# A change to a kernel

A Trainium2 kernel in raw Bass. Each change is traced through the code before it is run; then its result is given, and at the end why.

## The inputs

The reference program's inputs, by name, type and shape:

~~~text
x: float32 [32, 112, 256]
ctx_1024: float32 [32, 375, 256]
mask_1xSxS2_ff0: float32 [1, 112, 375]
g_xattn: float32 [1]
g_ffn: float32 [1]
L0_xattn_kernel_q: float32 [1, 1, 256, 256]
L0_xattn_kernel_k: float32 [1, 1, 256, 256]
L0_xattn_kernel_v: float32 [1, 1, 256, 256]
L0_xattn_bias_q: float32 [256]
L0_xattn_bias_k: float32 [256]
L0_xattn_bias_v: float32 [256]
L0_ffn_q_w: float32 [256, 256]
L0_ffn_q_b: float32 [256]
L0_ffn_k_w: float32 [256, 128]
L0_ffn_k_b: float32 [128]
L0_ffn_v_w: float32 [256, 128]
L0_ffn_v_b: float32 [128]
L0_ffn_o_w: float32 [256, 256]
L0_ffn_o_b: float32 [256]
L0_ffn_router_w: float32 [256, 8]
L0_ffn_router_b: float32 [8]
L0_ffn_w1: float32 [8, 256, 512]
L0_ffn_b1: float32 [8, 512]
L0_ffn_w2: float32 [8, 512, 256]
L0_ffn_b2: float32 [8, 256]
~~~

## The kernel

This version passes the check below. Parts that the changes do not touch are left out, as marked.

~~~python
from contextlib import ExitStack
import concourse.bass as bass
from concourse import mybir
ALU = mybir.AluOpType
ACT = mybir.ActivationFunctionType
AX = mybir.AxisListType
F32 = mybir.dt.float32
BF16 = mybir.dt.bfloat16
U32 = mybir.dt.uint32
I32 = mybir.dt.int32
B, S, D = 32, 112, 256
S2 = 375
KP, KC = 125, 3
DC = D // 128
H, KPH = 16, 8
LAT = H * KPH
STRIPS, SH = 4, 4
E, F = 8, 512
FC = F // 128
T = B * S
TILE = 128
# ... lines 22 to 24 left out
ROW = D + 4
EPS = 1e-5
C_ID = 0
# ... lines 28 to 31 left out
C_P = C_BASE + E
C_TOK = C_P + 1
C_J = C_TOK + B
C_K = C_J + NT
C_N = C_K + T // TILE
# ... lines 37 to 51 left out
def flamingo_block(nc, A, out):
    with ExitStack() as ctx:
# ... lines 54 to 57 left out
        def sem(name):
            return ctx.enter_context(nc.semaphore(name))
        rows_d = nc.dram_tensor("rows_d", (E * CAP, ROW), F32, kind="Internal").ap()
        y_d = nc.dram_tensor("y_d", (2 * T, D), F32, kind="Internal").ap()
        con = sb("con", [128, C_N])
# ... lines 63 to 67 left out
        bk = sb("bk", [128, DC])
# ... lines 69 to 76 left out
        ow = sb("ow", [128, D])
        ob = sb("ob", [128, DC])
        ob_row = sb("ob_row", [S, D])
        rw = sb("rw", [128, DC, E])
        rb = sb("rb", [S, E])
# ... lines 82 to 88 left out
        tri = sb("tri", [S, 128], BF16)
        one = sb("one", [S, 128], BF16)
        eps = sb("eps", [S, 1])
        half = sb("half", [S, 1])
        ident = con[:, C_ID:C_ID + 128]
        desc = con[0:S, C_DESC:C_DESC + E]
        xb = sb("xb", [S, B, D])
        ctx_in = sb("ctx_in", [KP, 2, KC, D])
        ctxT = sb("ctxT", [128, 2, DC, S2])
        kpT = sb("kpT", [128, 2, DC, S2])
        vp_all = sb("vp", [128, 2, KC, D])
        vp = vp_all[0:KP, :, :, :]
        xn = sb("xn", [S, 2, D])
        xnT = sb("xnT", [128, 2, DC, S])
        qpT = sb("qpT", [128, 2, DC, S])
        lgT = sb("lgT", [KP, 2, KC, S])
        att = sb("att", [S, 2, D])
        stats = sb("stats", [S, 2, 6])
        mv = sb("mv", [S, 2, 2])
        vare = sb("vare", [S, 2, 1])
        rstd = sb("rstd", [S, 2, 1])
# ... lines 110 to 113 left out
        hs = sb("hs", [S, 2, D])
        hsT = sb("hsT", [128, 2, DC, S])
        qx = sb("qx", [128, 2, SH, S])
        kT = sb("kT", [128, 2, S])
        vx = sb("vx", [S, 2, H, KPH + 1])
        mx = sb("mx", [S, 2, H])
        pT_all = sb("pT", [128, 2, H, S])
        probs = pT_all[0:S, 0, :, :]
        pT = pT_all[0:S, 1, :, :]
# ... lines 123 to 129 left out
        rden = sb("rden", [S, 2, H])
        ao = sb("ao", [S, 2, H, KPH])
        aoT = sb("aoT", [128, 2, S])
        mlaT = sb("mlaT", [128, 2, DC, S])
        row = sb("row", [S, 2, ROW])
        lg = sb("lg", [S, 2, E])
# ... lines 136 to 145 left out
        oh1 = sb("oh1", [S, 2, E])
        oh2 = sb("oh2", [S, 2, E])
# ... lines 148 to 150 left out
        oh = sb("oh", [S, 2, E], BF16)
        place = sb("place", [S, 2, E])
        pick1 = sb("pick1", [S, 2, E])
        pick2 = sb("pick2", [S, 2, E])
        slotf = sb("slotf", [S, 2, 2])
        slots = sb("slots", [S, 2, 2], U32)
        run = sb("run", [128, 2, E])
# ... lines 158 to 194 left out
        yin = [ctxT[0:S, :, :, :].rearrange("p a b c -> p (a b c)"), kpT[0:S, :, :, :].rearrange("p a b c -> p (a b c)")]
        pa = pb("pa", [128, 2, 512])
        ps = pb("ps", [128, 2, 512])
        pt = pb("pt", [128, 2, 512])
        pm = [pb("pm0", [128, 512]), pb("pm1", [128, 512])]
        s_con = sem("s_con")
        s_w = sem("s_w")
        s_xin = [sem("s_xin0"), sem("s_xin1")]
        s_ctx = [sem("s_ctx0"), sem("s_ctx1")]
        s_setup = sem("s_setup")
        s_bv = sem("s_bv")
        s_tanh = sem("s_tanh")
# ... lines 207 to 214 stand in the diff
        s_kpT = sem("s_kpT")
        s_vpa = sem("s_vpa")
        s_vpb = sem("s_vpb")
        s_vp_a = sem("s_vp_a")
        s_vp_b = sem("s_vp_b")
# ... lines 220 to 222 left out
        s_rstd = sem("s_rstd")
        s_xn = sem("s_xn")
# ... lines 225 to 227 left out
        s_qpT = sem("s_qpT")
        s_sc = sem("s_sc")
        s_lgT = sem("s_lgT")
        s_out = sem("s_out")
        s_att = sem("s_att")
# ... lines 233 to 239 left out
        s_hsT = sem("s_hsT")
        s_hsT_sb = sem("s_hsT_sb")
# ... lines 242 to 244 left out
        s_vx = sem("s_vx")
        s_s0 = sem("s_s0")
        s_s1 = sem("s_s1")
        s_max0 = sem("s_max0")
        s_max1 = sem("s_max1")
        s_sub0 = sem("s_sub0")
        s_sub1 = sem("s_sub1")
        s_T0 = sem("s_T0")
        s_T1 = sem("s_T1")
        s_pT0 = sem("s_pT0")
        s_pT1 = sem("s_pT1")
        s_exp0 = sem("s_exp0")
        s_exp1 = sem("s_exp1")
        s_av = sem("s_av")
        s_rden = sem("s_rden")
        s_ao = sem("s_ao")
        s_aoT = sem("s_aoT")
        s_aoT_sb = sem("s_aoT_sb")
        s_mla = sem("s_mla")
        s_mlaT = sem("s_mlaT")
        s_row = sem("s_row")
        s_tok = sem("s_tok")
        s_rt = sem("s_rt")
        s_lg = sem("s_lg")
# ... lines 269 to 284 left out
        s_oh = sem("s_oh")
        s_prefix = sem("s_prefix")
        s_run = sem("s_run")
        s_place = sem("s_place")
        s_pick = sem("s_pick")
        s_slotf = sem("s_slotf")
        s_slots = sem("s_slots")
        s_scat = [sem("s_scat0"), sem("s_scat1")]
# ... lines 293 to 329 left out
        s_ysum = sem("s_ysum")
        s_out_d = sem("s_out_d")
        s_started = sem("s_started")
        def pos(n):
            return max(n, 0) if isinstance(n, int) else n
# ... lines 335 to 340 stand in the diff
                return lambda lag: 0 <= i - lag < B
            lo, hi = LAST + 2, B - 2
            for i in range(-1, lo):
                iteration(i, i % 2, live(i))
            with eng.Fori(lo, hi - 1, 2) as i:
                iteration(i, 0, lambda lag: True)
                iteration(i + 1, 1, lambda lag: True)
            for i in range(hi, B + LAST):
# ... lines 349 to 360 left out
        def _(sp):
            nc.sync.dma_start(con[:], A["con"]).then_inc(s_con, 16)
            loads = [
                (wk, A["wk"].rearrange("(c p) n -> p c n", p=128)), (wv, A["wv"].rearrange("(c p) n -> p c n", p=128)),
                (wq, A["wq"].rearrange("(c p) n -> p c n", p=128)),
                (bk, A["bk"]), (bq, A["bq"]), (gates, A["gates"]), (maskT, A["maskT"]),
# ... lines 367 to 369 left out
                (fq_b, A["q_b"]), (fk_b, A["k_b"]), (fv_b, A["v_b"]), (ow, A["o_w"][0:LAT, :]), (ob, A["ob"]),
                (ob_row, A["o_b"].partition_broadcast(S)), (rw, A["router_w"].rearrange("(c p) n -> p c n", p=128)),
                (rb, A["router_b"].partition_broadcast(S)),
# ... lines 373 to 392 left out
            for e in range(E):
                r = sp.value_load(zidx[0:1, e:e + 1], min_val=e * CAP, max_val=e * CAP + T)
                nc.sync.dma_start(rows_d[bass.ds(r, TILE), :], zrow[:]).then_inc(s_pad, 16)
            sp.wait_ge(s_table, 2)
            for u in range(2):
                sp.wait_ge(s_scat[u], 16 * B)
            sp.wait_ge(s_pad, 16 * E)
            def load_tile(t, u):
                if not (isinstance(t, int) and t < 4):
                    sp.wait_ge(s_xtT, t - 3)
                    sp.wait_ge(s_dst, t - 3)
                r = sp.value_load(table_r[0:1, t:t + 1] if isinstance(t, int) else table_r[0:1, bass.ds(t, 1)],
                                  min_val=0, max_val=(E - 1) * CAP + T)
                nc.sync.dma_start(xt[:, u, :], rows_d[bass.ds(r, TILE), :]).then_inc(s_xt[u], 16)
# ... lines 407 to 413 left out
            for g in range(B // 2):
                sp.wait_ge(s_ysum, pos(g - 1))
# ... lines 416 to 418 left out
            sp.wait_ge(s_out_d, 16 * (B // 2))
        @block.tensor
        def _(pe):
            mm = nc.tensor.matmul
            pe.wait_ge(s_bv, 8)
            pe.wait_ge(s_setup, SETUP)
            pe.wait_ge(s_con, 16)
            pe.wait_ge(s_w, 16 * N_LOADS)
# ... lines 427 to 441 stand in the diff
                                                   probs[:, 8 * half_ + h, :], ident[0:S, 0:S])
                    return last
                if live(3):
# ... lines 445 to 465 stand in the diff
                    for d in range(DC):
                        last = mm(pa[:, m, 0:S2], wk[:, d, m * 128:(m + 1) * 128], ctxT[:, u(0), d, :],
# ... lines 468 to 482 stand in the diff
                    for d in range(DC):
                        last = mm(pm[0][0:S, 2 * S:2 * S + LAT], hsT[:, u(2), d, :], fv[:, d, :],
                                  start=d == 0, stop=d == DC - 1)
                    last.then_inc(s_qkv, 1)
                if live(3):
                    pe.wait_ge(s_exp1, b(3) + 1)
                    pe.wait_ge(s_pT0, b(3) + 1)
# ... lines 490 to 517 stand in the diff
                        pe.wait_ge(s_vx, b(2) + 1)
                    else:
                        pe.wait_ge(s_qpT, pos(i))
                    for m in range(DC):
                        for d in range(DC):
                            last = mm(pm[0][:, m * S:(m + 1) * S], wq[:, d, m * 128:(m + 1) * 128], xnT[:, u(0), d, :],
                                      start=d == 0, stop=d == DC - 1)
                    last.then_inc(s_qp, 1)
                if live(1):
                    pe.wait_ge(s_kpT, b(1) + 1)
                    pe.wait_ge(s_qpT, b(1) + 1)
# ... lines 529 to 570 stand in the diff
                        mm(o, one[0:32, 0:KP], bv_sum2[:], start=True, stop=False)
                        for d in range(DC):
                            last = mm(o, ctxT[:, u(0), d, c * KP:(c + 1) * KP], wv[:, d, :],
                                      start=False, stop=d == DC - 1)
                    return last
# ... lines 576 to 604 stand in the diff
            pe.wait_ge(s_run, B)
            def expert(t):
                return pe.value_load(table_e[0:1, t:t + 1] if isinstance(t, int) else table_e[0:1, bass.ds(t, 1)],
                                     min_val=0, max_val=E - 1)
            def tiles(t, par, live):
                v, v1 = par % 2, (par + 1) % 2
                if live(t):
                    e = expert(t)
                    pe.wait_ge(s_xtT_sb, t + 1)
                    pe.wait_ge(s_hb, pos(t - 1))
                    for d in range(DC):
                        last = mm(pa[:, v, :], xtT[:, v, d, :], w1[:, bass.ds(e, 1), d, :].rearrange("p o f -> p (o f)"),
                                  start=d == 0, stop=d == DC - 1)
                    last.then_inc(s_h1, 1)
                if live(t + 1):
                    q1 = (par + 1) % 4
                    pe.wait_ge(s_xt[q1], 4 * (t + 1 - q1) + 16)
                    pe.wait_ge(s_xtT_sb, pos(t))
                    for d in range(DC):
                        last = nc.tensor.transpose(pm[v1][:, d * TILE:(d + 1) * TILE],
                                                   xt[:, q1, d * 128:(d + 1) * 128], ident)
                    last.then_inc(s_xtT, 1)
                if live(t - 2):
                    e2 = expert(t - 2)
                    pe.wait_ge(s_hT_sb, pos(t - 1))
                    pe.wait_ge(s_yb, pos(t - 3))
                    for f in range(FC):
                        last = mm(pt[:, v, 0:D], hT[:, v, f, :], w2[:, bass.ds(e2, 1), f, :].rearrange("p o f -> p (o f)"),
                                  start=f == 0, stop=f == FC - 1)
                    last.then_inc(s_h2, 1)
                if live(t - 1):
                    pe.wait_ge(s_hg, pos(t))
                    pe.wait_ge(s_hT_sb, pos(t - 2))
                    for f in range(FC):
                        last = nc.tensor.transpose(ps[:, v1, f * TILE:(f + 1) * TILE], hg[:, v1, f * 128:(f + 1) * 128],
                                                   ident)
                    last.then_inc(s_hT, 1)
            tile_pipeline(pe, tiles)
        @block.scalar
        def _(act):
            a = nc.scalar.activation
            act.wait_ge(s_w, 16 * N_LOADS)
            a(tanh_g[:], gates[:], ACT.Tanh).then_inc(s_tanh, 1)
            act.wait_ge(s_setup, SETUP)
            def iteration(i, par, live):
                u = lambda lag: (par - lag) % 2
# ... lines 651 to 657 stand in the diff
                    nc.scalar.dma_start(b1[:].rearrange("p e f -> p (e f)"), A["b1"].partition_broadcast(128)).then_inc(s_experts, 16)
                    nc.scalar.dma_start(b2[:].rearrange("p e f -> p (e f)"), A["b2"].partition_broadcast(128)).then_inc(s_experts, 16)
                if live(3):
                    act.wait_ge(s_T0, b(3) + 1)
                    act.wait_ge(s_av, pos(b(3)))
# ... lines 663 to 674 stand in the diff
                    act.wait_ge(s_qx, b(2) + 1)
                    a(vx[:, u(2), :, 0:KPH], pm[0][0:S, 2 * S:2 * S + LAT].rearrange("p (h d) -> p h d", h=H),
                      ACT.Copy).then_inc(s_vx, 1)
                if live(3):
                    act.wait_ge(s_T1, b(3) + 1)
                    a(pT[:, 8:16, :].rearrange("p (g j) s -> p g (j s)", g=2), pt[0:S, :, 0:SH * S], ACT.Copy)\
                        .then_inc(s_pT1, 1)
                if live(0):
                    act.wait_ge(s_kpb, i + 1)
                    a(kpT[:, u(0), 1, :], pa[:, 1, 0:S2], ACT.Relu, bias=bk[:, 1:2]).then_inc(s_kpT, 1)
                    act.wait_ge(s_qp, i + 1)
                    for m in range(DC):
                        last = a(qpT[:, u(0), m, :], pm[0][:, m * S:(m + 1) * S], ACT.Relu, bias=bq16[:, m:m + 1],
                                 scale=float(D) ** -0.5)
                    last.then_inc(s_qpT, 1)
# ... lines 690 to 717 stand in the diff
                if live(t):
                    act.wait_ge(s_hb, t + 1)
                    act.wait_ge(s_hT, pos(t - 1))
                    a(hg[:, v, :], hb[:, v, :], ACT.Gelu).then_inc(s_hg, 1)
                if live(t - 1):
                    act.wait_ge(s_hT, pos(t))
                    act.wait_ge(s_h2, pos(t - 2))
                    a(hT[:, v1, :, :].rearrange("p f s -> p (f s)"), ps[:, v1, :], ACT.Copy).then_inc(s_hT_sb, 1)
            tile_pipeline(act, tiles)
            for g in range(B // 2):
                act.wait_ge(s_ysum, g + 1)
                nc.scalar.dma_start(out[2 * g:2 * g + 2].rearrange("b p n -> p b n"), xb[:, 2 * g:2 * g + 2, :])\
                    .then_inc(s_out_d, 16)
        @block.vector
        def _(dve):
            v = nc.vector
            v.memset(vx[:], 1.0).then_inc(s_setup, 1)
            v.memset(one[:], 1.0).then_inc(s_setup, 1)
# ... lines 736 to 740 left out
            v.tensor_copy(tri[:], con[0:S, C_TRI:C_TRI + 128]).then_inc(s_setup, 1)
            v.tensor_copy(run[:, 1, :], con[:, C_BASE:C_BASE + E]).then_inc(s_setup, 1)
            dve.wait_ge(s_w, 16 * N_LOADS)
            v.tensor_copy(fq[:].rearrange("p c (h k) -> p c h k", h=H),
                          fq_raw.rearrange("p c (h k) -> p c h k", k=D // H)[:, :, :, 0:KPH]).then_inc(s_setup, 1)
            v.tensor_scalar(bq16[:], bq[:], float(D) ** -0.5, None, ALU.mult).then_inc(s_setup, 1)
            v.tensor_copy(bv_parts[0], bv).then_inc(s_bv, 1)
            dve.wait_ge(s_bv, 1)
            v.tensor_tensor(bv_rest[0], bv, bv_parts[0], ALU.subtract).then_inc(s_bv, 1)
            v.tensor_scalar(bv_sum[0], bv_parts[0], con[0:32, 0:1], None, ALU.mult).then_inc(s_bv, 1)
# ... lines 751 to 753 left out
            v.tensor_tensor(bv_rest[1], bv_rest[0], bv_parts[1], ALU.subtract).then_inc(s_bv, 1)
            v.scalar_tensor_tensor(out=bv_sum[1], in0=bv_parts[1], scalar=con[0:32, 1:2], in1=bv_sum[0],
                                   op0=ALU.mult, op1=ALU.add).then_inc(s_bv, 1)
# ... lines 757 to 759 left out
            v.scalar_tensor_tensor(out=bv_sum[2], in0=bv_parts[2], scalar=con[0:32, 2:3], in1=bv_sum[1],
                                   op0=ALU.mult, op1=ALU.add).then_inc(s_bv, 1)
            dve.wait_ge(s_tanh, 1)
            v.tensor_scalar(moe_g[:], tanh_g[:, 1:2], 0.3, None, ALU.mult).then_inc(s_moeg, 1)
            dve.wait_ge(s_setup, SETUP - 1)
            dve.wait_ge(s_moeg, 1)
            v.memset(zrow[:, D + 1:D + 2], float(2 * T)).then_inc(s_setup, 1)
            def at(t, b):
                return t[:, b:b + 1, :] if isinstance(b, int) else t[:, bass.ds(b, 1), :]
            def flat(ap):
                return ap.rearrange("p o n -> p (o n)")
# ... lines 771 to 788 stand in the diff
                    dve.wait_ge(s_rz, b(4) + 1)
                    v.tensor_scalar(pr[:, w, :], pe_[:, w, :], rz[:, w, :], None, ALU.mult).then_inc(s_pr, 1)
                    dve.wait_ge(s_pr, b(4) + 1)
                    v.tensor_reduce(m1[:, w, :], pr[:, w, :], AX.X, ALU.max).then_inc(s_m1, 1)
                    dve.wait_ge(s_m1, b(4) + 1)
                    v.scalar_tensor_tensor(out=k1[:, w, :], in0=pr[:, w, :], scalar=m1[:, w, :], in1=desc,
                                               op0=ALU.is_equal, op1=ALU.mult).then_inc(s_k1, 1)
                    dve.wait_ge(s_k1, b(4) + 1)
                    v.tensor_reduce(row[:, w, D:D + 1], k1[:, w, :], AX.X, ALU.max).then_inc(s_x1, 1)
                if live(2):
                    dve.wait_ge(s_qkv, b(2) + 1)
                    dve.wait_ge(s_kT, b(2) + 1)
                    v.scalar_tensor_tensor(
                        out=qx[:, u(2), :, :], in0=pm[0][:, 0:S].unsqueeze(1).broadcast_to([128, SH, S]),
                        scalar=fq_b[:, 0:1], in1=con[:, C_SELQ:C_SELQ + SH].unsqueeze(2).broadcast_to([128, SH, S]),
                        op0=ALU.add, op1=ALU.mult).then_inc(s_qx, 1)
                if live(4):
                    dve.wait_ge(s_x1, b(4) + 1)
                    v.tensor_scalar(oh1[:, w, :], desc, row[:, w, D:D + 1], None, ALU.is_equal).then_inc(s_oh1, 1)
                if live(0):
                    dve.wait_ge(s_xnT, i + 1)
                    v.tensor_copy(xnT[:, u(0), :, :].rearrange("p c s -> p (c s)"), pm[1][:, 0:DC * S]).then_inc(s_xnT_sb, 1)
                if live(4):
                    dve.wait_ge(s_oh1, b(4) + 1)
                    v.scalar_tensor_tensor(out=pr2[:, w, :], in0=oh1[:, w, :], scalar=-2.0, in1=pr[:, w, :],
                                               op0=ALU.mult, op1=ALU.add).then_inc(s_pr2, 1)
                    dve.wait_ge(s_pr2, b(4) + 1)
                    v.tensor_reduce(m2[:, w, :], pr2[:, w, :], AX.X, ALU.max).then_inc(s_m2, 1)
                    dve.wait_ge(s_m2, b(4) + 1)
                    v.scalar_tensor_tensor(out=k2[:, w, :], in0=pr2[:, w, :], scalar=m2[:, w, :], in1=desc,
                                               op0=ALU.is_equal, op1=ALU.mult).then_inc(s_k2, 1)
                    dve.wait_ge(s_k2, b(4) + 1)
                    v.tensor_reduce(xo2[:, w, :], k2[:, w, :], AX.X, ALU.max).then_inc(s_x2e, 1)
                if live(2):
                    dve.wait_ge(s_s0, b(2) + 1)
                    v.tensor_reduce(mx[:, u(2), 0:8], ps[0:S, :, 0:SH * S].rearrange("p g (j t) -> p g j t", j=SH),
                                    AX.X, ALU.max).then_inc(s_max0, 1)
                    dve.wait_ge(s_max0, b(2) + 1)
                    dve.wait_ge(s_T0, pos(b(2)))
                    v.tensor_tensor(probs[:, 0:8, :].rearrange("p (g j) t -> p g j t", g=2),
                                    ps[0:S, :, 0:SH * S].rearrange("p g (j t) -> p g j t", j=SH),
                                    mx[:, u(2), 0:8].rearrange("p (g j) -> p g j", g=2).unsqueeze(3)
                                    .broadcast_to([S, 2, SH, S]), ALU.subtract).then_inc(s_sub0, 1)
                if live(1):
                    dve.wait_ge(s_sc, b(1) + 1)
                    v.scalar_tensor_tensor(out=lgT[:, u(1), :, :].rearrange("p c s -> p (c s)"),
                                               in0=pm[1][0:KP, 0:KC * S], scalar=0.0,
                                               in1=maskT[:].rearrange("p c s -> p (c s)"),
                                               op0=ALU.max, op1=ALU.add).then_inc(s_lgT, 1)
                if live(4):
                    dve.wait_ge(s_x2e, b(4) + 1)
                    v.tensor_scalar(oh2[:, w, :], desc, xo2[:, w, :], None, ALU.is_equal).then_inc(s_oh2, 1)
                    v.tensor_scalar(dsum[:, w, :], m1[:, w, :], m2[:, w, :], 1e-8, ALU.add, ALU.add).then_inc(s_dsum, 1)
                    dve.wait_ge(s_dsum, b(4) + 1)
                    v.reciprocal(rdsum[:, w, :], dsum[:, w, :]).then_inc(s_rdsum, 1)
                    dve.wait_ge(s_oh2, b(4) + 1)
                    v.tensor_tensor(oh[:, w, :], oh1[:, w, :], oh2[:, w, :], ALU.add).then_inc(s_oh, 1)
                    dve.wait_ge(s_rdsum, b(4) + 1)
                    v.tensor_scalar(row[:, w, D + 2:D + 3], m1[:, w, :], rdsum[:, w, :], moe_g[0:S, :], ALU.mult, ALU.mult)
                    v.tensor_scalar(row[:, w, D + 3:D + 4], m2[:, w, :], rdsum[:, w, :], moe_g[0:S, :],
                                        ALU.mult, ALU.mult).then_inc(s_meta, 1)
                if live(-1):
                    n0 = held(dve, 8 * (i + 1 - u(-1)) + 16)
                    dve.wait_ge(s_started, 1)
                    dve.wait_ge(s_xin[u(-1)], n0)
                    v.bn_stats(stats[:, u(-1), :], flat(at(xb, i + 1))).then_inc(s_stats, 1)
                    n0 = held(dve, i + 2)
# ... lines 856 to 892 stand in the diff
                                           in1=flat(at(xb, b(1))), op0=ALU.mult, op1=ALU.add).then_inc(s_x2, 1)
                    n0 = held(dve, b(1) + 1)
                    dve.wait_ge(s_started, 1)
                    dve.wait_ge(s_x2, n0)
                    v.bn_stats(stats2[:, u(1), :], flat(at(xb, b(1)))).then_inc(s_stats2, 1)
                    n0 = held(dve, b(1) + 1)
# ... lines 899 to 924 stand in the diff
            v.tensor_copy(zidx[:], end[0:1, :]).then_inc(s_zidx, 1)
            v.tensor_tensor(cnt[:], end, con[:, C_BASE:C_BASE + E], ALU.subtract).then_inc(s_cnt, 1)
            dve.wait_ge(s_cnt, 1)
            v.tensor_tensor(cnt_k, cnt[:].unsqueeze(2).broadcast_to([128, E, T // TILE]),
                                con[:, C_K:C_N].unsqueeze(1).broadcast_to([128, E, T // TILE]), ALU.is_gt).then_inc(s_cntk, 1)
            dve.wait_ge(s_cntk, 1)
            v.tensor_reduce(ntile[:], cnt_k, AX.X, ALU.add).then_inc(s_ntile, 1)
            dve.wait_ge(s_ntile, 1)
            v.tensor_tensor_scan(ends[:], ones8[:], ntile[:], 0.0, ALU.mult, ALU.add).then_inc(s_ends, 1)
            dve.wait_ge(s_ends, 1)
            J = con[:, C_J:C_J + NT]
            ends_b = ends[:].unsqueeze(1).broadcast_to([128, NT, E])
            v.tensor_tensor(ge, J.unsqueeze(2).broadcast_to([128, NT, E]), ends_b, ALU.is_ge).then_inc(s_ge, 1)
            dve.wait_ge(s_ge, 1)
            v.tensor_reduce(tile_e[:], ge, AX.X, ALU.add).then_inc(s_te, 1)
            v.tensor_tensor(gc, ge, ends_b, ALU.mult).then_inc(s_gc, 1)
            dve.wait_ge(s_gc, 1)
            v.tensor_reduce(tile_s[:], gc, AX.X, ALU.max).then_inc(s_ts, 1)
            dve.wait_ge(s_te, 1)
            v.tensor_scalar(tile_v[:], tile_e[:], float(E) - 0.5, None, ALU.is_lt).then_inc(s_tv, 1)
            dve.wait_ge(s_ts, 1)
            v.tensor_tensor(tile_k[:], J, tile_s[:], ALU.subtract).then_inc(s_tk, 1)
            dve.wait_ge(s_tv, 1)
            v.tensor_tensor(tile_ev[:], tile_e[:], tile_v[:], ALU.mult).then_inc(s_tev, 1)
            dve.wait_ge(s_tk, 1)
            dve.wait_ge(s_tev, 1)
            v.tensor_scalar(tile_er[:], tile_e[:], float(CAP), None, ALU.mult).then_inc(s_ter, 1)
            v.tensor_scalar(tile_d[:], tile_ev[:], -1.0, float(E), ALU.mult, ALU.add).then_inc(s_td, 1)
            v.tensor_copy(table_e[:], tile_ev[0:1, :]).then_inc(s_table, 1)
            dve.wait_ge(s_ter, 1)
            v.scalar_tensor_tensor(out=tile_r[:], in0=tile_k[:], scalar=float(TILE), in1=tile_er[:],
# ... lines 956 to 1075 left out
~~~

## The check

Each version is built for the chip and then run in the instruction-level simulator with its race detector on. The run must end, and the outputs must be finite and agree with the reference within bounds. A version can fail by a data race, a semaphore race, a deadlock, NaN or inf, wrong values, a read of memory that it has not written, or a refusal by the build. The simulator fills memory that was never written with NaN and refuses most reads of bytes that still belong to an earlier tile. The race detector takes semaphore waits and drains, with what follows from them, as order. Queue order serves between TensorE's matmuls and transposes, except in the row-tile case below; on another engine it does not order a compute instruction's write after an earlier compute instruction's read, whatever the distance. It also counts as data races, when nothing orders them, two engines on one PSUM bank and 32-partition quadrant, reads included; two matmuls from different row tiles of one tiling mode into one bank and quadrant; and two Pool instructions in which different Q7 cores both read or both write the same 16 partitions, the cores being counted from each operand's start partition. A wait on an engine's compute instruction covers its earlier compute instructions. Most reads of SBUF or PSUM bytes last written under another tensor's name are refused, padding included.

## Change 1, to the kernel above

~~~diff
--- before.py
+++ after.py
@@ -207,8 +207,7 @@
         s_moeg = sem("s_moeg")
         s_experts = sem("s_experts")
         s_ctxT = sem("s_ctxT")
-        s_ctxT_v = sem("s_ctxT_v")
-        s_ctxT_a = sem("s_ctxT_a")
+        s_ctxT_sb = sem("s_ctxT_sb")
         s_kpa = sem("s_kpa")
         s_kpb = sem("s_kpb")
         s_kpT0 = sem("s_kpT0")
@@ -335,6 +334,7 @@
         def held(eng, n):
             return n if isinstance(n, int) else eng.to_reg(n)
         LAST = 4
+        P_EXP = SH * S
         SETUP = 10
         def pipeline(eng, iteration):
             def live(i):
@@ -427,15 +427,6 @@
             def iteration(i, par, live):
                 u = lambda lag: (par - lag) % 2
                 b = lambda lag: i - lag
-                if live(0):
-                    pe.wait_ge(s_vp_b, pos(i))
-                    pe.wait_ge(s_vp_a, pos(i))
-                    pe.wait_ge(s_ctx[u(0)], 8 * (i - u(0) + 2))
-                    for d in range(DC):
-                        for c in range(KC):
-                            last = nc.tensor.transpose(pa[:, d, c * KP:(c + 1) * KP],
-                                                       ctx_in[:, u(0), c, d * 128:(d + 1) * 128], ident[0:KP, 0:KP])
-                    last.then_inc(s_ctxT, 1)
                 def keys_on_partitions(half_):
                     for h in range(8):
                         last = nc.tensor.transpose(pt[0:S, h // SH, (h % SH) * S:(h % SH + 1) * S],
@@ -445,21 +436,34 @@
                     pe.wait_ge(s_exp0, b(3) + 1)
                     pe.wait_ge(s_pT1, pos(b(3)))
                     keys_on_partitions(0).then_inc(s_T0, 1)
-                if live(4):
-                    pe.wait_ge(s_mlaT, b(4) + 1)
+                if live(0):
+                    pe.wait_ge(s_vp_b, pos(i))
+                    pe.wait_ge(s_vp_a, pos(i))
+                    pe.wait_ge(s_ctx[u(0)], 8 * (i - u(0) + 2))
+                    for d in range(DC):
+                        for c in range(KC):
+                            last = nc.tensor.transpose(pa[:, d, c * KP:(c + 1) * KP],
+                                                       ctx_in[:, u(0), c, d * 128:(d + 1) * 128], ident[0:KP, 0:KP])
+                    last.then_inc(s_ctxT, 1)
+                if live(4):
                     pe.wait_ge(s_aoT_sb, b(4) + 1)
-                    for d in range(DC):
-                        last = mm(pm[0][0:S, 0:E], mlaT[:, u(4), d, :], rw[:, d, :], start=d == 0, stop=d == DC - 1)
-                    last.then_inc(s_rt, 1)
+                    if live(2):
+                        pe.wait_ge(s_att, b(2) + 1)
+                    else:
+                        pe.wait_ge(s_lg, b(4))
+                    mm(pm[1][0:S, 0:D], aoT[:, u(4), :], ow[:, :], start=True, stop=True)
+                    for m in range(DC):
+                        last = mm(pm[1][:, D + m * S:D + (m + 1) * S], ow[:, m * 128:(m + 1) * 128], aoT[:, u(4), :],
+                                  start=True, stop=True)
+                    last.then_inc(s_mla, 1)
                 if live(2):
                     pe.wait_ge(s_hs, b(2) + 1)
                     if live(4):
-                        pe.wait_ge(s_mlaT, b(4) + 1)
-                        pe.wait_ge(s_row, b(4) + 1)
+                        pe.wait_ge(s_aoT_sb, b(4) + 1)
                     else:
-                        pe.wait_ge(s_att, b(2) + 1)
+                        pe.wait_ge(s_qpT, pos(i))
                     for d in range(DC):
-                        last = nc.tensor.transpose(pm[1][:, d * S:(d + 1) * S], hs[:, u(2), d * 128:(d + 1) * 128],
+                        last = nc.tensor.transpose(pm[0][:, d * S:(d + 1) * S], hs[:, u(2), d * 128:(d + 1) * 128],
                                                    ident[0:S, 0:S])
                     last.then_inc(s_hsT, 1)
                 def context_keys(m):
@@ -468,15 +472,16 @@
                                   start=d == 0, stop=d == DC - 1)
                     return last
                 if live(0):
-                    pe.wait_ge(s_ctxT_v, i + 1)
-                    pe.wait_ge(s_ctxT_a, i + 1)
+                    pe.wait_ge(s_ctxT_sb, i + 1)
                     context_keys(0).then_inc(s_kpa, 1)
+                if live(4):
+                    pe.wait_ge(s_mlaT, b(4) + 1)
+                    pe.wait_ge(s_row, b(4) + 1)
+                    for d in range(DC):
+                        last = mm(pm[1][0:S, 0:E], mlaT[:, u(4), d, :], rw[:, d, :], start=d == 0, stop=d == DC - 1)
+                    last.then_inc(s_rt, 1)
                 if live(2):
                     pe.wait_ge(s_hsT_sb, b(2) + 1)
-                    if live(4):
-                        pe.wait_ge(s_lg, b(4) + 1)
-                    else:
-                        pe.wait_ge(s_qpT, pos(i))
                     for w, o in ((fq, 0), (fk, S)):
                         for d in range(DC):
                             mm(pm[0][:, o:o + S], w[:, d, :], hsT[:, u(2), d, :], start=d == 0, stop=d == DC - 1)
@@ -490,28 +495,31 @@
                     keys_on_partitions(1).then_inc(s_T1, 1)
                 if live(0):
                     pe.wait_ge(s_xn, i + 1)
-                    if live(2):
-                        pe.wait_ge(s_hsT_sb, b(2) + 1)
+                    if live(4):
+                        pe.wait_ge(s_lg, b(4) + 1)
+                    elif live(2):
+                        pe.wait_ge(s_att, b(2) + 1)
                     else:
                         pe.wait_ge(s_xnT_sb, pos(i))
                     for d in range(DC):
                         last = nc.tensor.transpose(pm[1][:, d * S:(d + 1) * S], xn[:, u(0), d * 128:(d + 1) * 128],
                                                    ident[0:S, 0:S])
                     last.then_inc(s_xnT, 1)
-                if live(0):
                     context_keys(1).then_inc(s_kpb, 1)
-                def scores(half_):
-                    for k in range(2):
-                        st = slice(32 * (2 * half_ + k), 32 * (2 * half_ + k) + 32)
-                        for j in range(SH):
-                            last = mm(ps[0:S, k, j * S:(j + 1) * S], qx[st, u(2), j, :], kT[st, u(2), :],
-                                      start=True, stop=True)
-                    return last
+                def score(half_, n):
+                    k, j = n // SH, n % SH
+                    st = slice(32 * (2 * half_ + k), 32 * (2 * half_ + k) + 32)
+                    return mm(ps[0:S, k, j * S:(j + 1) * S], qx[st, u(2), j, :], kT[st, u(2), :],
+                              start=True, stop=True)
                 if live(2):
                     pe.wait_ge(s_qx, b(2) + 1)
                     pe.wait_ge(s_kT, b(2) + 1)
                     pe.wait_ge(s_sub1, pos(b(2)))
-                    scores(0).then_inc(s_s0, 1)
+                    if live(5):
+                        pe.wait_ge(s_run, b(5) + 1)
+                    for n in range(8):
+                        last = score(0, n)
+                    last.then_inc(s_s0, 1)
                 if live(0):
                     pe.wait_ge(s_xnT_sb, i + 1)
                     if live(2):
@@ -529,42 +537,12 @@
                     if live(0):
                         pe.wait_ge(s_xnT_sb, i + 1)
                     else:
-                        pe.wait_ge(s_hsT_sb, b(2) + 1)
+                        pe.wait_ge(s_lg, b(4) + 1)
                     for c in range(KC):
                         for d in range(DC):
                             last = mm(pm[1][0:KP, c * S:(c + 1) * S], kpT[:, u(1), d, c * KP:(c + 1) * KP],
                                       qpT[:, u(1), d, :], start=d == 0, stop=d == DC - 1)
                     last.then_inc(s_sc, 1)
-                if live(3):
-                    pe.wait_ge(s_pT1, b(3) + 1)
-                    if live(0):
-                        pe.wait_ge(s_qpT, i + 1)
-                    elif live(2):
-                        pe.wait_ge(s_vx, b(2) + 1)
-                    else:
-                        pe.wait_ge(s_lg, b(4) + 1)
-                    for h in range(H):
-                        last = mm(pm[0][0:S, h * (KPH + 1):(h + 1) * (KPH + 1)], pT[:, h, :], vx[:, u(3), h, :],
-                                  start=True, stop=True)
-                    last.then_inc(s_av, 1)
-                if live(2):
-                    pe.wait_ge(s_sub0, b(2) + 1)
-                    scores(1).then_inc(s_s1, 1)
-                if live(4):
-                    pe.wait_ge(s_oh, b(4) + 1)
-                    if live(3):
-                        pe.wait_ge(s_ao, b(3) + 1)
-                    else:
-                        pe.wait_ge(s_lg, b(4) + 1)
-                    mm(pm[0][:, 0:E], tri[:, :], oh[:, u(4), :], start=True, stop=True)
-                    mm(pm[0][:, E:2 * E], one[:, :], oh[:, u(4), :], start=True, stop=True).then_inc(s_prefix, 1)
-                if live(1):
-                    pe.wait_ge(s_lgT, b(1) + 1)
-                    pe.wait_ge(s_vp_a, b(1) + 1)
-                    pe.wait_ge(s_vp_b, b(1) + 1)
-                    for c in range(KC):
-                        last = mm(pm[1][0:S, 0:D], lgT[:, u(1), c, :], vp[:, u(1), c, :], start=c == 0, stop=c == KC - 1)
-                    last.then_inc(s_out, 1)
                 def values(cs):
                     for c in cs:
                         o = pa[0:KP, c // 2, (c % 2) * D:(c % 2 + 1) * D]
@@ -576,29 +554,57 @@
                 if live(0):
                     pe.wait_ge(s_kpT0, i + 1)
                     values((0, 1)).then_inc(s_vpa, 1)
+                def weighted(h):
+                    return mm(pm[0][0:S, h * (KPH + 1):(h + 1) * (KPH + 1)], pT[:, h, :], vx[:, u(3), h, :],
+                              start=True, stop=True)
                 if live(3):
-                    pe.wait_ge(s_ao, b(3) + 1)
-                    if live(4):
-                        pe.wait_ge(s_run, b(4) + 1)
-                    nc.tensor.transpose(pm[0][:, 0:S], ao[:, u(3), :, :].rearrange("p h d -> p (h d)"),
-                                        ident[0:S, 0:S]).then_inc(s_aoT, 1)
+                    pe.wait_ge(s_pT1, b(3) + 1)
+                    if live(0):
+                        pe.wait_ge(s_qpT, i + 1)
+                    elif live(2):
+                        pe.wait_ge(s_vx, b(2) + 1)
+                    else:
+                        pe.wait_ge(s_aoT_sb, b(4) + 1)
+                    for h in range(2):
+                        weighted(h)
+                if live(1):
+                    pe.wait_ge(s_lgT, b(1) + 1)
+                    pe.wait_ge(s_vp_a, b(1) + 1)
+                    pe.wait_ge(s_vp_b, b(1) + 1)
+                for c in range(KC):
+                    if live(1):
+                        last = mm(pm[1][0:S, 0:D], lgT[:, u(1), c, :], vp[:, u(1), c, :], start=c == 0, stop=c == KC - 1)
+                        if c == KC - 1:
+                            last.then_inc(s_out, 1)
+                    if live(3):
+                        for h in range(2 + 2 * c, 4 + 2 * c):
+                            weighted(h)
+                if live(2):
+                    pe.wait_ge(s_sub0, b(2) + 1)
+                for n in range(7):
+                    if live(2):
+                        score(1, n)
+                    if live(3):
+                        weighted(8 + n)
+                if live(4):
+                    pe.wait_ge(s_oh, b(4) + 1)
+                    if not live(2):
+                        pe.wait_ge(s_sub1, B)
+                        pe.wait_ge(s_run, b(4))
+                    mm(ps[:, 1, P_EXP:P_EXP + E], tri[:, :], oh[:, u(4), :], start=True, stop=True)
+                    mm(ps[:, 1, P_EXP + E:P_EXP + 2 * E], one[:, :], oh[:, u(4), :], start=True, stop=True)\
+                        .then_inc(s_prefix, 1)
+                if live(2):
+                    score(1, 7).then_inc(s_s1, 1)
+                if live(3):
+                    weighted(15).then_inc(s_av, 1)
                 if live(0):
                     pe.wait_ge(s_kpT, i + 1)
                     values((2,)).then_inc(s_vpb, 1)
                 if live(3):
-                    pe.wait_ge(s_aoT_sb, b(3) + 1)
-                    if live(1):
-                        pe.wait_ge(s_att, b(1) + 1)
-                    elif live(2):
-                        pe.wait_ge(s_hsT_sb, b(2) + 1)
-                    else:
-                        pe.wait_ge(s_mlaT, b(4) + 1)
-                        pe.wait_ge(s_row, b(4) + 1)
-                    mm(pm[1][0:S, 0:D], aoT[:, u(3), :], ow[:, :], start=True, stop=True)
-                    for m in range(DC):
-                        last = mm(pm[1][:, D + m * S:D + (m + 1) * S], ow[:, m * 128:(m + 1) * 128], aoT[:, u(3), :],
-                                  start=True, stop=True)
-                    last.then_inc(s_mla, 1)
+                    pe.wait_ge(s_ao, b(3) + 1)
+                    nc.tensor.transpose(pm[0][:, 0:S], ao[:, u(3), :, :].rearrange("p h d -> p (h d)"),
+                                        ident[0:S, 0:S]).then_inc(s_aoT, 1)
             pipeline(pe, iteration)
             pe.wait_ge(s_table, 2)
             pe.wait_ge(s_experts, 16 * 4)
@@ -651,7 +657,9 @@
                 b = lambda lag: i - lag
                 if live(0):
                     act.wait_ge(s_ctxT, i + 1)
-                    a(ctxT[:, u(0), 1, :], pa[:, 1, 0:S2], ACT.Copy).then_inc(s_ctxT_a, 1)
+                    for d in range(DC):
+                        last = a(ctxT[:, u(0), d, :], pa[:, d, 0:S2], ACT.Copy)
+                    last.then_inc(s_ctxT_sb, 1)
                 if isinstance(i, int) and i == 1:
                     nc.scalar.dma_start(w1[:], A["w1"].rearrange("e (c p) f -> p e c f", p=128)).then_inc(s_experts, 16)
                     nc.scalar.dma_start(w2[:], A["w2"].rearrange("e (c p) f -> p e c f", p=128)).then_inc(s_experts, 16)
@@ -663,12 +671,21 @@
                     a(pT[:, 0:8, :].rearrange("p (g j) s -> p g (j s)", g=2), pt[0:S, :, 0:SH * S], ACT.Copy)\
                         .then_inc(s_pT0, 1)
                 if live(4):
+                    act.wait_ge(s_mla, b(4) + 1)
+                    for m in range(DC):
+                        last = a(mlaT[:, u(4), m, :], pm[1][:, D + m * S:D + (m + 1) * S], ACT.Identity,
+                                 bias=ob[:, m:m + 1])
+                    last.then_inc(s_mlaT, 1)
+                if live(3):
+                    act.wait_ge(s_sub1, b(3) + 1)
+                    a(probs[:, 8:16, :], probs[:, 8:16, :], ACT.Exp, scale=float(KPH) ** -0.5).then_inc(s_exp1, 1)
+                if live(0):
+                    act.wait_ge(s_kpa, i + 1)
+                    a(kpT[:, u(0), 0, :], pa[:, 0, 0:S2], ACT.Relu, bias=bk[:, 0:1]).then_inc(s_kpT0, 1)
+                if live(4):
                     act.wait_ge(s_nmx, b(4) + 1)
                     a(pe_[:, u(4), :], lg[:, u(4), :], ACT.Exp, bias=nmx[:, u(4), :], scale=1.0,
                       accum_out=zs[:, u(4), :]).then_inc(s_pe, 1)
-                if live(0):
-                    act.wait_ge(s_kpa, i + 1)
-                    a(kpT[:, u(0), 0, :], pa[:, 0, 0:S2], ACT.Relu, bias=bk[:, 0:1]).then_inc(s_kpT0, 1)
                 if live(2):
                     act.wait_ge(s_qkv, b(2) + 1)
                     a(kT[:, u(2), :], pm[0][:, S:2 * S], ACT.Identity, bias=fk_b[:, 0:1]).then_inc(s_kT, 1)
@@ -690,28 +707,19 @@
                 if live(2):
                     act.wait_ge(s_sub0, b(2) + 1)
                     a(probs[:, 0:8, :], probs[:, 0:8, :], ACT.Exp, scale=float(KPH) ** -0.5).then_inc(s_exp0, 1)
+                if live(0):
+                    act.wait_ge(s_vpa, i + 1)
+                    a(vp[:, u(0), 0:2, :].rearrange("p c n -> p (c n)"), pa[0:KP, 0, :], ACT.Relu).then_inc(s_vp_a, 1)
                 if live(1):
                     act.wait_ge(s_out, b(1) + 1)
                     act.wait_ge(s_x2, pos(b(1) - 1))
                     a(att[:, u(1), :], pm[1][0:S, 0:D], ACT.Relu).then_inc(s_att, 1)
                 if live(0):
-                    act.wait_ge(s_vpa, i + 1)
-                    a(vp[:, u(0), 0:2, :].rearrange("p c n -> p (c n)"), pa[0:KP, 0, :], ACT.Relu).then_inc(s_vp_a, 1)
+                    act.wait_ge(s_vpb, i + 1)
+                    a(vp[:, u(0), 2, :], pa[0:KP, 1, 0:D], ACT.Relu).then_inc(s_vp_b, 1)
                 if live(3):
                     act.wait_ge(s_aoT, b(3) + 1)
                     a(aoT[:, u(3), :], pm[0][:, 0:S], ACT.Identity, bias=fv_b[:, 0:1]).then_inc(s_aoT_sb, 1)
-                if live(2):
-                    act.wait_ge(s_sub1, b(2) + 1)
-                    a(probs[:, 8:16, :], probs[:, 8:16, :], ACT.Exp, scale=float(KPH) ** -0.5).then_inc(s_exp1, 1)
-                if live(0):
-                    act.wait_ge(s_vpb, i + 1)
-                    a(vp[:, u(0), 2, :], pa[0:KP, 1, 0:D], ACT.Relu).then_inc(s_vp_b, 1)
-                if live(3):
-                    act.wait_ge(s_mla, b(3) + 1)
-                    for m in range(DC):
-                        last = a(mlaT[:, u(3), m, :], pm[1][:, D + m * S:D + (m + 1) * S], ACT.Identity,
-                                 bias=ob[:, m:m + 1])
-                    last.then_inc(s_mlaT, 1)
             pipeline(act, iteration)
             def tiles(t, par, live):
                 v, v1 = par % 2, (par + 1) % 2
@@ -771,18 +779,28 @@
             def iteration(i, par, live):
                 u = lambda lag: (par - lag) % 2
                 b = lambda lag: i - lag
-                if live(0):
-                    dve.wait_ge(s_ctxT, i + 1)
-                    v.tensor_copy(ctxT[:, u(0), 0, :], pa[:, 0, 0:S2]).then_inc(s_ctxT_v, 1)
+                if live(2):
+                    dve.wait_ge(s_hsT, b(2) + 1)
+                    v.tensor_copy(hsT[:, u(2), :, :].rearrange("p c s -> p (c s)"), pm[0][:, 0:DC * S]).then_inc(s_hsT_sb, 1)
+                if live(4):
+                    if not (isinstance(i, int) and b(4) < 2):
+                        dve.wait_ge(s_scat[u(4)], 16 * (b(4) - u(4)))
+                    dve.wait_ge(s_mla, b(4) + 1)
+                    dve.wait_ge(s_mlaT, b(4) + 1)
+                    v.tensor_tensor(row[:, u(4), 0:D], pm[1][0:S, 0:D], ob_row[:], ALU.add).then_inc(s_row, 1)
+                    v.tensor_copy(row[:, u(4), D + 1:D + 2],
+                                  con[0:S, C_TOK + b(4):C_TOK + b(4) + 1] if isinstance(i, int)
+                                  else con[0:S, bass.ds(b(4) + C_TOK, 1)]).then_inc(s_tok, 1)
                 if live(4):
                     w = u(4)
                     dve.wait_ge(s_rt, b(4) + 1)
-                    v.tensor_tensor(lg[:, w, :], pm[0][0:S, 0:E], rb[:], ALU.add).then_inc(s_lg, 1)
+                    v.tensor_tensor(lg[:, w, :], pm[1][0:S, 0:E], rb[:], ALU.add).then_inc(s_lg, 1)
                     dve.wait_ge(s_lg, b(4) + 1)
                     v.tensor_reduce(nmx[:, w, :], lg[:, w, :], AX.X, ALU.max, negate=True).then_inc(s_nmx, 1)
-                if live(2):
-                    dve.wait_ge(s_hsT, b(2) + 1)
-                    v.tensor_copy(hsT[:, u(2), :, :].rearrange("p c s -> p (c s)"), pm[1][:, 0:DC * S]).then_inc(s_hsT_sb, 1)
+                if live(0):
+                    dve.wait_ge(s_rstd, i + 1)
+                    v.tensor_scalar(xn[:, u(0), :], flat(at(xb, i)), mv[:, u(0), 0:1], rstd[:, u(0), :],
+                                    ALU.subtract, ALU.mult).then_inc(s_xn, 1)
                 if live(4):
                     dve.wait_ge(s_pe, b(4) + 1)
                     v.reciprocal(rz[:, w, :], zs[:, w, :]).then_inc(s_rz, 1)
@@ -856,37 +874,6 @@
                     dve.wait_ge(s_started, 1)
                     dve.wait_ge(s_stats, n0)
                     v.bn_aggr(mv[:, u(-1), :], stats[:, u(-1), :]).then_inc(s_mv, 1)
-                if live(3):
-                    av = pm[0][0:S, 0:H * (KPH + 1)].rearrange("p (h d) -> p h d", h=H)
-                    dve.wait_ge(s_av, b(3) + 1)
-                    v.reciprocal(rden[:, u(3), :].unsqueeze(2), av[:, :, KPH:KPH + 1]).then_inc(s_rden, 1)
-                    dve.wait_ge(s_rden, b(3) + 1)
-                    v.tensor_tensor(ao[:, u(3), :, :], av[:, :, 0:KPH],
-                                    rden[:, u(3), :].unsqueeze(2).broadcast_to([S, H, KPH]), ALU.mult).then_inc(s_ao, 1)
-                if live(2):
-                    dve.wait_ge(s_s1, b(2) + 1)
-                    v.tensor_reduce(mx[:, u(2), 8:16], ps[0:S, :, 0:SH * S].rearrange("p g (j t) -> p g j t", j=SH),
-                                    AX.X, ALU.max).then_inc(s_max1, 1)
-                if live(4):
-                    w, old = u(4), u(5)
-                    dve.wait_ge(s_prefix, b(4) + 1)
-                    dve.wait_ge(s_run, pos(b(4)))
-                    v.tensor_tensor(place[:, w, :], pm[0][0:S, 0:E], run[0:S, old, :], ALU.add).then_inc(s_place, 1)
-                    v.tensor_tensor(run[:, w, :], pm[0][:, E:2 * E], run[:, old, :], ALU.add).then_inc(s_run, 1)
-                    dve.wait_ge(s_place, b(4) + 1)
-                    v.scalar_tensor_tensor(out=pick1[:, w, :], in0=oh1[:, w, :], scalar=1.0, in1=place[:, w, :],
-                                           op0=ALU.mult, op1=ALU.mult, accum_out=slotf[:, w, 0:1])
-                    v.scalar_tensor_tensor(out=pick2[:, w, :], in0=oh2[:, w, :], scalar=1.0, in1=place[:, w, :],
-                                               op0=ALU.mult, op1=ALU.mult, accum_out=slotf[:, w, 1:2]).then_inc(s_slotf, 1)
-                    dve.wait_ge(s_slotf, b(4) + 1)
-                    v.tensor_copy(slots[:, w, :], slotf[:, w, :]).then_inc(s_slots, 1)
-                if live(2):
-                    dve.wait_ge(s_max1, b(2) + 1)
-                    dve.wait_ge(s_T1, pos(b(2)))
-                    v.tensor_tensor(probs[:, 8:16, :].rearrange("p (g j) t -> p g j t", g=2),
-                                    ps[0:S, :, 0:SH * S].rearrange("p g (j t) -> p g j t", j=SH),
-                                    mx[:, u(2), 8:16].rearrange("p (g j) -> p g j", g=2).unsqueeze(3)
-                                    .broadcast_to([S, 2, SH, S]), ALU.subtract).then_inc(s_sub1, 1)
                 if live(1):
                     dve.wait_ge(s_att, b(1) + 1)
                     v.scalar_tensor_tensor(out=flat(at(xb, b(1))), in0=att[:, u(1), :], scalar=tanh_g[0:S, 0:1],
@@ -899,26 +886,46 @@
                     dve.wait_ge(s_started, 1)
                     dve.wait_ge(s_stats2, n0)
                     v.bn_aggr(mv2[:, u(1), :], stats2[:, u(1), :]).then_inc(s_mv2, 1)
-                if live(-1):
-                    dve.wait_ge(s_rstd, i + 2)
-                    v.tensor_scalar(xn[:, u(-1), :], flat(at(xb, i + 1)), mv[:, u(-1), 0:1], rstd[:, u(-1), :],
-                                    ALU.subtract, ALU.mult).then_inc(s_xn, 1)
+                if live(3):
+                    av = pm[0][0:S, 0:H * (KPH + 1)].rearrange("p (h d) -> p h d", h=H)
+                    dve.wait_ge(s_av, b(3) + 1)
+                    v.reciprocal(rden[:, u(3), :].unsqueeze(2), av[:, :, KPH:KPH + 1]).then_inc(s_rden, 1)
+                    dve.wait_ge(s_rden, b(3) + 1)
+                    v.tensor_tensor(ao[:, u(3), :, :], av[:, :, 0:KPH],
+                                    rden[:, u(3), :].unsqueeze(2).broadcast_to([S, H, KPH]), ALU.mult).then_inc(s_ao, 1)
+                if live(2):
+                    dve.wait_ge(s_s1, b(2) + 1)
+                    v.tensor_reduce(mx[:, u(2), 8:16], ps[0:S, :, 0:SH * S].rearrange("p g (j t) -> p g j t", j=SH),
+                                    AX.X, ALU.max).then_inc(s_max1, 1)
+                if live(4):
+                    w, old = u(4), u(5)
+                    dve.wait_ge(s_prefix, b(4) + 1)
+                    dve.wait_ge(s_run, pos(b(4)))
+                    v.tensor_tensor(place[:, w, :], ps[0:S, 1, P_EXP:P_EXP + E], run[0:S, old, :], ALU.add).then_inc(s_place, 1)
+                    v.tensor_tensor(run[:, w, :], ps[:, 1, P_EXP + E:P_EXP + 2 * E], run[:, old, :], ALU.add).then_inc(s_run, 1)
                 if live(1):
                     dve.wait_ge(s_rstd2, b(1) + 1)
                     v.tensor_scalar(hs[:, u(1), :], flat(at(xb, b(1))), mv2[:, u(1), 0:1], rstd2[:, u(1), :],
                                     ALU.subtract, ALU.mult).then_inc(s_hs, 1)
+                if live(2):
+                    dve.wait_ge(s_max1, b(2) + 1)
+                    dve.wait_ge(s_T1, pos(b(2)))
+                    v.tensor_tensor(probs[:, 8:16, :].rearrange("p (g j) t -> p g j t", g=2),
+                                    ps[0:S, :, 0:SH * S].rearrange("p g (j t) -> p g j t", j=SH),
+                                    mx[:, u(2), 8:16].rearrange("p (g j) -> p g j", g=2).unsqueeze(3)
+                                    .broadcast_to([S, 2, SH, S]), ALU.subtract).then_inc(s_sub1, 1)
+                if live(4):
+                    dve.wait_ge(s_place, b(4) + 1)
+                    v.scalar_tensor_tensor(out=pick1[:, w, :], in0=oh1[:, w, :], scalar=1.0, in1=place[:, w, :],
+                                           op0=ALU.mult, op1=ALU.mult, accum_out=slotf[:, w, 0:1])
+                    v.scalar_tensor_tensor(out=pick2[:, w, :], in0=oh2[:, w, :], scalar=1.0, in1=place[:, w, :],
+                                               op0=ALU.mult, op1=ALU.mult, accum_out=slotf[:, w, 1:2]).then_inc(s_slotf, 1)
+                    dve.wait_ge(s_slotf, b(4) + 1)
+                    v.tensor_copy(slots[:, w, :], slotf[:, w, :]).then_inc(s_slots, 1)
+                if live(1):
                     dve.wait_ge(s_hs, b(1) + 1)
                     v.scalar_tensor_tensor(out=flat(at(xb, b(1))), in0=hs[:, u(1), :], scalar=tanh_g[0:S, 1:2],
                                            in1=flat(at(xb, b(1))), op0=ALU.mult, op1=ALU.add).then_inc(s_base, 1)
-                if live(3):
-                    if not (isinstance(i, int) and b(3) < 2):
-                        dve.wait_ge(s_scat[u(3)], 16 * (b(3) - u(3)))
-                    dve.wait_ge(s_mla, b(3) + 1)
-                    dve.wait_ge(s_mlaT, b(3) + 1)
-                    v.tensor_tensor(row[:, u(3), 0:D], pm[1][0:S, 0:D], ob_row[:], ALU.add).then_inc(s_row, 1)
-                    v.tensor_copy(row[:, u(3), D + 1:D + 2],
-                                  con[0:S, C_TOK + b(3):C_TOK + b(3) + 1] if isinstance(i, int)
-                                  else con[0:S, bass.ds(b(3) + C_TOK, 1)]).then_inc(s_tok, 1)
             pipeline(dve, iteration)
             end = run[:, (B - 1) % 2, :]
             dve.wait_ge(s_run, B)
~~~

### Trace

1. Hunks in diff order.
 - Semaphores: `s_ctxT_v` and `s_ctxT_a` become `s_ctxT_sb`. `P_EXP = 448` is added.
 - PE: T0 moves ahead of the context transposes. `mla` moves from lag 3 to lag 4, in pm[1]. `hsT` moves from pm[1] to pm[0], and `rt` from pm[0] to pm[1].
 - PE: `xnT` and `sc` get new waits. Scores are split per matmul. `weighted` matmuls are interleaved with `out` and with score half 1. The prefix moves to ps bank 1, columns 448..463. `aoT` goes last.
 - ACT: both ctxT copies are on ACT, `mlaT` moves to lag 4, `exp1` to lag 3, and the tail is reordered.
 - DVE: the ctxT copy is gone. `row` moves to lag 4 and `xn` to lag 0. The x2/stats2 group comes before ao. place/run read ps, pick comes after sub1, and `base` is last.

2. Does the prefix fit its bank? `ps` gives each k one 2 KiB bank of 512 fp32. Scores use 0..447, tri 448..455 and one 456..463. It fits. All these matmuls are `start=True, stop=True` on disjoint columns, so the Trainium skill's PSUM page (`first_mm` clears bits, not data) makes the shared bank harmless.

3. Does a row tile conflict arise there? `score(1,6)` and `score(1,7)` use rows 96..127 in 32-row mode, while the prefix uses K=112 in full-row mode. These are not different row tiles of one tiling mode, and their bytes are disjoint. Halves 0 and 1 do use different row tiles in one bank (32 and 96). `pe.wait_ge(s_sub0, b(2) + 1)` lies between them, and `s_sub1` precedes the next half 0.

4. Can DVE read ps bank 1 while PE writes it? `s_prefix` fires before `score(1, 7)`, so that wait alone would leave an overlap. DVE, however, first passes `dve.wait_ge(s_s1, b(2) + 1)` for max1, and place comes after it. At i=34 and 35 live(2) is false and score(1,7) is not issued. The next PE writer is half 0. It waits `s_sub1` and, with live(5), `s_run >= b(5)+1`. At i=5 that is 1, the increment of batch 0 made at i=4; at i=20 it is 16, from batch 15 at i=19. At i=34 the prefix waits `s_sub1 >= 32` and `s_run >= 30`; at i=35 it waits `s_run >= 31`. Every earlier read is covered.

5. pm[1], in PE order.
 - `mla` waits `s_att >= b(2)+1`. At i=4 that is 3, batch 2 done at i=3; at i=20 it is 19; at i=33 it is 32. At i=34 the other branch waits `s_lg >= 30`, from i=33.
 - `rt` waits `s_mlaT` and `s_row`, both readers of mla. `row` itself waits `s_mlaT`, so ACT and DVE do not share the bank at one time.
 - `xnT` waits `s_lg >= b(4)+1`. At i=2 it waits `s_att >= 1`, at i=1 `s_xnT_sb >= 1`.
 - `sc` waits `s_xnT_sb`, or at i=32 `s_lg >= 29`.
 - `out` waits `s_lgT`.
 No reader is left uncovered.

6. pm[0].
 - `hsT` waits `s_aoT_sb >= b(4)+1`: at i=4, 1, set at i=3. At i=2 and 3 it waits `s_qpT >= i`.
 - qkv waits `s_hsT_sb`, which closes the removed `s_lg`/`s_qpT` pair.
 - kT, qx and vx are chained: qx waits `s_kT`, vx waits `s_qx`. qp waits `s_vx` with live(2).
 - `weighted` waits `s_qpT >= i+1`, at i=32 and 33 `s_vx`, and at i=34 `s_aoT_sb >= 31`.
 - `aoT` waits `s_ao`; ao and rden are the readers. The removed `s_run` wait belonged to a prefix that no longer uses this bank.

7. Are all heads covered? h is 0,1; then 2,3 / 4,5 / 6,7 over c; then 8..14; then 15 with `s_av`. That makes 16. `out` accumulates in pm[1] while `weighted` writes pm[0], so start flags do not clear its bits.

8. pa: ACT reads both halves, and `s_ctxT_sb` comes from the second copy, so the first is covered. keys(0), keys(1), values(0,1) after `s_kpT0` and values(2) after `s_kpT` keep their waits. The next transposes wait `s_vp_a` and `s_vp_b`. ACT overwrites ctxT[u(0)] two trips later, after `s_vpb` of that batch.

9. SBUF slots.
 - probs[8:16]: `exp1` of b(3) waits `s_sub1 >= b(3)+1`, T1 waits `s_exp1`, and sub1 of b(2) waits `s_T1 >= b(2)`.
 - aoT[u(3)]: the reader is mla of batch b(5) on the previous trip; ACT waited `s_mla` there.
 - mlaT: ACT waited `s_nmx` two batches back, which follows rt.
 - ao: DVE waited `s_mla(b(4))`, which follows the older aoT transpose.
 - kT[u(2)]: its old reader is score half 1 of b(4), covered by `s_sub1 >= b(3)+1` before kT.
 - vx: covered by `s_aoT` of b(4) on the trip before.

10. Row and statistics. `s_scat[u(4)] >= 16*(b(4)-u(4))`: batch 2 needs 32, two scatters of batch 0, which agrees with the final `16 * B`. Batches 0 and 1 are static and skip it. x1 and meta write later on the same queue, after that wait. For `xn`, batch 0 at i=0 uses mv from i=-1. mv[u(-1)] is rewritten after DVE has waited on its own later increments, such as `s_rz` or `s_stats`. `base` waits `s_hs`, which orders its xb write after the hs read.

11. Does a cycle arise? PE: T0, ctxT, mla, hsT, keys0, rt, qkv, T1, xnT, keys1, s0, qp, sc, vpa, out, prefix, s1, av, vpb, aoT. ACT: ctxT, pT0, mlaT, exp1, kpT0, pe, kT, vx, pT1, kpT, qpT, exp0, vp_a, att, vp_b, aoT_sb. DVE: hsT_sb, row, lg, nmx, xn, pr chain, qx, xnT_sb, sub0, lgT, oh, mv, x2, mv2, ao, max1, place, hs, sub1, slots, base. Each waited item stands earlier in its own engine's list than anything needing the waiter: rt needs mlaT and row, both before any qkv wait; prefix needs oh, which precedes the `s_att` wait; out needs lgT, before oh. No cycle among the three.

12. An order shift touches hidden code. DVE formerly made `slots` before `mv2`; now `hs` waits `s_rstd2` before `slots` is made. An engine issuing the scatter ahead of rstd2 would close a cycle. The deciding lines are left out, and nothing printed shows that order.

13. Into the expert phase: PE waits `s_run >= B`, covering DVE reads of ps and pm[1]; `s_aoT_sb >= 32` at i=35 covers pm[0]. Reads of pt ended before `weighted`.

14. Weighing: the printed lines close every moved PSUM access. The riskiest is the prefix in ps bank 1, closed by DVE's `s_s1` wait ahead of place and PE's `s_run >= b(5)+1`. The remaining doubt is the unseen order of rstd2 and scatter, which would show as a hang. The forecast is a pass.

Verdict before the run: it passes the check (chance of passing: 80 in 100).

### Result

The version passed the check.

## Why change 1 passed

A near version deadlocked:

~~~text
DeadlockException: Deadlock detected!
simulate(): machine quiescent with 33 timeline(s) still parked — deadlock:
  core 0 I-2871: parked on SemWait { wait: SyncWait { sync_type: semaphore, id: 113, ant_name: Some("s_kpa"), wait_mode: sem_ge_imm, wait_value: Some(5), wait_reg: None }, receive_overhead_ns: 8 }
  core 0 I-3438: parked on SemWait { wait: SyncWait { sync_type: semaphore, id: 141, ant_name: Some("s_hsT"), wait_mode: sem_ge_imm, wait_value: Some(3), wait_reg: None }, receive_overhead_ns: 7 }
[cut]
~~~

From that version to this one (the hunks that bear on the fault; 3 others are left out):

~~~diff
--- before.py
+++ after.py
@@ -460,10 +460,9 @@
                     pe.wait_ge(s_hs, b(2) + 1)
                     if live(4):
-                        pe.wait_ge(s_mlaT, b(4) + 1)
-                        pe.wait_ge(s_row, b(4) + 1)
+                        pe.wait_ge(s_aoT_sb, b(4) + 1)
                     else:
-                        pe.wait_ge(s_att, b(2) + 1)
+                        pe.wait_ge(s_qpT, pos(i))
                     for d in range(DC):
-                        last = nc.tensor.transpose(pm[1][:, d * S:(d + 1) * S], hs[:, u(2), d * 128:(d + 1) * 128],
+                        last = nc.tensor.transpose(pm[0][:, d * S:(d + 1) * S], hs[:, u(2), d * 128:(d + 1) * 128],
                                                    ident[0:S, 0:S])
                     last.then_inc(s_hsT, 1)
@@ -791,5 +782,5 @@
                 if live(2):
                     dve.wait_ge(s_hsT, b(2) + 1)
-                    v.tensor_copy(hsT[:, u(2), :, :].rearrange("p c s -> p (c s)"), pm[1][:, 0:DC * S]).then_inc(s_hsT_sb, 1)
+                    v.tensor_copy(hsT[:, u(2), :, :].rearrange("p c s -> p (c s)"), pm[0][:, 0:DC * S]).then_inc(s_hsT_sb, 1)
                 if live(4):
                     if not (isinstance(i, int) and b(4) < 2):
~~~

The place that could most easily have hung is the `hsT` transpose on PE from i=4 on. DVE opens its trip with `dve.wait_ge(s_hsT, b(2) + 1)`, and only after that copy does it compute `row` for b(4). So PE must not need this trip's `s_row` before it issues `hsT`. This version puts the transpose in pm[0] and waits `pe.wait_ge(s_aoT_sb, b(4) + 1)`, an increment that ACT made on the trip before, with the last read of pm[0].

The near version kept `hsT` in pm[1], which `mla` had just filled, and so waited for its readers: `pe.wait_ge(s_row, b(4) + 1)`. At i=4 PE needs `s_row` at 1, while DVE is parked on `s_hsT` at 3, ahead of `row`. The message shows that second wait, I-3438. I-2871, `s_kpa` at 5, is ACT behind the stalled PE, since `context_keys(0)` follows `hsT`. The PE wait itself is in the cut part; the code gives it.

The rule, from code and message: a wait is unmeetable when its increment stands behind a wait on the waiter's own later instruction. The original kernel had the same `s_row` wait, but made `row` at lag 3, one trip earlier.

On a chip. No chip run of this version is shown, and a pass in the simulator leaves that open.

The trace in hindsight. Step 11 decided it: its DVE list has `hsT_sb` before `row`, its PE list has `hsT` before `rt`, and step 6 gives `hsT` a wait on `s_aoT_sb`, 1 at i=4, set at i=3. The `hsT`/`row` pair was never tested by name; step 11 names `rt`, prefix and `out`, and step 14 called the prefix in ps the riskiest place.



Step 12 rested on left-out lines, the order of rstd2 against the scatter. The pass settles in the simulator that this order closes no cycle.

To carry over. When a stage moves to a later trip in a software pipeline, recheck each wait on its semaphore: the increment that used to come from the trip before may now stand behind a wait on the waiter's own next instruction.
